# A change to a kernel

A Trainium2 kernel in raw Bass. Each change is traced through the code before it is run; then its result is given, and at the end why.

## The inputs

From the reference program:

~~~python
kernel_name = 'mk_gps_d2_gnn_r8_d6e15e'
~~~

The reference program's inputs, by name, type and shape:

~~~text
x: float32 [6250, 256]
src: int32 [200000]
dst: int32 [200000]
edge_type_8: int32 [200000]
L0_gnn_W: float32 [8, 256, 256]
L0_gnn_W_root: float32 [256, 256]
L0_gnn_bias: float32 [256]
L0_mix_Wqkv: float32 [256, 768]
L0_mix_Wproj: float32 [256, 256]
L0_mix_bproj: float32 [256]
L0_mix_ln_g: float32 [256]
L0_mix_ln_b: float32 [256]
L0_mix_Wg1: float32 [256, 64]
L0_mix_bg1: float32 [64]
L0_mix_Wg2: float32 [64, 256]
L0_mix_bg2: float32 [256]
L0_ffn_W_fx: float32 [256, 512]
L0_ffn_b_fx: float32 [512]
L0_ffn_W_x: float32 [256, 512]
L0_ffn_b_x: float32 [512]
L0_ffn_W_slice: float32 [64, 64]
L0_ffn_b_slice: float32 [64]
L0_ffn_W_q: float32 [64, 64]
L0_ffn_W_k: float32 [64, 64]
L0_ffn_W_v: float32 [64, 64]
L0_ffn_W_out: float32 [512, 256]
L0_ffn_b_out: float32 [256]
L0_ffn_temperature: float32 [1, 8, 1, 1]
L1_gnn_w_neigh: float32 [256, 256]
L1_gnn_w_self: float32 [256, 256]
L1_gnn_b_self: float32 [256]
L1_mix_Wqkv: float32 [1536, 256]
L1_mix_Wout: float32 [256, 512]
L1_mix_bout: float32 [256]
L1_ffn_router_w: float32 [8, 256]
L1_ffn_w1: float32 [8, 256, 256]
L1_ffn_b1: float32 [8, 256]
L1_ffn_w2: float32 [8, 256, 256]
L1_ffn_b2: float32 [8, 256]
~~~

## The kernel

This version passes the check below. Parts that the changes do not touch are left out, as marked.

~~~python
import concourse.bass as bass
from concourse import mybir
from contextlib import ExitStack
FP32 = mybir.dt.float32
BF16 = mybir.dt.bfloat16
I32 = mybir.dt.int32
U16 = mybir.dt.uint16
ALU = mybir.AluOpType
ACT = mybir.ActivationFunctionType
AX = mybir.AxisListType.X
P = 128
N = 6250
C = 256
KC = C // P
NT = -(-N // P)
# ... lines 16 to 18 left out
R = 8
ET = -(-E // P)
GRP = 4
G = -(-ET // GRP)
T = G * GRP
BPB = 4
NPR = -(-(G + NT - 1) // BPB) * BPB
# ... lines 26 to 31 left out
TB = -(-ET // P)
# ... lines 33 to 35 left out
PROWS = 80
SCAT = 20
# ... lines 38 to 46 stand in the diff
SPARE = NST - -(-2 * N // P)
REG = NE * CAPT + SPARE
OR = 6
def build(nc, x, src, dst, etype, gnn0_w, gnn0_root, gnn0_bias, mix_wqkv, mix_wq_t, mix_wproj, mix_bproj,
# ... lines 51 to 55 left out
    with ctx:
# ... lines 57 to 118 left out
        def sem(name):
            name = share.get(name, (name, 0))[0]
            if name not in sems:
                sems[name] = ctx.enter_context(nc.semaphore(name))
            return sems[name]
# ... lines 124 to 134 left out
        swt_d = dram("slice_weights_t", (NT, P, 512))
# ... lines 136 to 139 left out
        acc = sb("acc", [P, NT, C])
        idx_t = sb("idx_t", [P, TW], I32)
        dl_t = sb("dl_t", [P, (NPR + 4) * GRP])
# ... lines 143 to 154 left out
        ident = sb("ident", [P, P])
        identb = sb("identb", [P, P], BF16)
        iota = sb("iota", [P, P])
        ones = sb("ones", [P, P])
# ... lines 159 to 164 left out
        tri_b = sb("tri_b", [P, P], BF16)
        ones_b = sb("ones_b", [P, P], BF16)
# ... lines 167 to 170 left out
        bank = [ctx.enter_context(nc.psum_tensor(f"bank{i}", [P, 512], FP32)) for i in range(8)]
# ... lines 172 to 174 left out
            def take(self, cols, dt=FP32, parts=P):
                words_ = -(-cols // 2) if dt in (BF16, U16) else cols
                a = arena[0:parts, self.at:self.at + words_]
                self.at += words_
                assert self.at <= 30000, self.at
                return a if dt == FP32 else a.bitcast(dt)
        ar = Arena()
# ... lines 182 to 231 left out
        ar = Arena(sort_at)
# ... lines 233 to 235 left out
        ar = Arena()
# ... lines 237 to 263 left out
        after_norm0 = max(ar.at, 13400)
        ar = Arena(after_norm0)
        c_oh = [ar.take(GRP * P, BF16).rearrange("p (j n) -> p j n", j=GRP) for _ in range(CPT)]
        c_toh = [ar.take(GRP * R, BF16).rearrange("p (j n) -> p j n", j=GRP) for _ in range(CPT)]
        zerob = ar.take(512, BF16)
        ar = Arena(after_norm0)
# ... lines 270 to 275 stand in the diff
        oht = [ar.take(GRP * P, BF16) for _ in range(BPB)]
        wsel = [ar.take(GRP * 3 * R).rearrange("p (j k n) -> p j k n", j=GRP, k=3) for _ in range(2)]
# ... lines 278 to 280 left out
        ar = Arena(0)
# ... lines 282 to 290 left out
        ar = Arena(after_weights0)
# ... lines 292 to 306 left out
        ar = Arena()
# ... lines 308 to 342 left out
        f_sum = ar.take(4)
        f_rsum = ar.take(4)
# ... lines 345 to 351 stand in the diff
        a_veps = [ar.take(1) for _ in range(2)]
        a_rstd = [ar.take(1) for _ in range(2)]
# ... lines 354 to 358 left out
        a_sw = [ar.take(512) for _ in range(2)]
        a_swt = [ar.take(512) for _ in range(2)]
        after_a = ar.at
        ar = Arena(after_a)
# ... lines 363 to 366 left out
        ar = Arena()
# ... lines 368 to 371 left out
        w_rt = ar.take(KC * 8).rearrange("p (k n) -> p k n", k=KC)
# ... lines 373 to 378 left out
        kv_at = ar.at
        logits = ar.take(NT * 8).rearrange("p (t e) -> p t e", e=8)
        pick = [ar.take(NT * 8).rearrange("p (t e) -> p t e", e=8) for _ in range(2)]
# ... lines 382 to 389 stand in the diff
        r_nt = ar.take(8)
# ... lines 391 to 404 left out
        ar = Arena(kv_at)
# ... lines 406 to 419 left out
        ar = Arena(after_c)
        c_x3 = [ar.take(C) for _ in range(3)]
        c_x4t = [ar.take(C) for _ in range(2)]
# ... lines 423 to 427 left out
        ar = Arena(after_norm0)
# ... lines 429 to 434 left out
        x4 = [ar.take(C) for _ in range(XR)]
        ar = Arena(x4_at)
# ... lines 437 to 439 left out
        ar = Arena(after_c)
# ... lines 441 to 445 left out
        def upto(step, value):
            return sem(step), value + share.get(step, (step, 0))[1]
        def due(value):
            return not isinstance(value, int) or value > 0
        def alone(eng):
            eng.nop(nofuse=True)
        def node_tiles(eng):
            yield 0, 0, 0
            yield 1, 1, 0
            with eng.Fori(1, NT // 2) as i:
                yield 2 * i, 0, i
                yield 2 * i + 1, 1, i
            yield NT - 1, 0, NT // 2
# ... lines 459 to 464 left out
        def skewed(eng):
            none = (None, None, None)
# ... lines 467 to 472 left out
        def is_last(t):
            return isinstance(t, int) and t == NT - 1
        def rows_of(t):
            return LAST if is_last(t) else P
# ... lines 477 to 486 left out
        def tile(v, t):
            return v[t, :, :] if isinstance(t, int) else v[bass.ds(t, 1), :, :].rearrange("a p c -> (a p) c")
        def at(v, t):
            return v[:, t, :] if isinstance(t, int) else v[:, bass.ds(t, 1), :].rearrange("p a c -> p (a c)")
        def span(v, start, n):
            return v[:, start:start + n] if isinstance(start, int) else v[:, bass.ds(start, n)]
# ... lines 493 to 517 left out
        def staged(eng):
            def stages(u):
                return [(u - k, (u - k) % 2, (u - k) // 2) if 0 <= u - k < NT else (None, None, None) for k in range(3)]
            for u in range(4):
                yield stages(u)
            with eng.Fori(2, NT // 2) as i:
                yield [(2 * i, 0, i), (2 * i - 1, 1, i - 1), (2 * i - 2, 0, i - 1)]
                yield [(2 * i + 1, 1, i), (2 * i, 0, i), (2 * i - 1, 1, i - 1)]
            for u in range(NT - 1, NT + 2):
                yield stages(u)
# ... lines 528 to 533 stand in the diff
                yield w
        def load_indices(sp, pre, chunk, half):
            first = chunk * (RS * GRP)
            sp.dma_start(idx_s[:, RS * GRP * half:RS * GRP * (half + 1)], span(idx_t, first, RS * GRP)).then_inc(sem(f"{pre}_idx{half}"), 16)
# ... lines 538 to 556 left out
        def gather_rows(pool, pre, table):
            for i, n in chunks(pool):
                for h in range(n):
# ... lines 560 to 567 left out
                    for j in range(GRP):
                        k = GRP * h + j
                        at_ = C * (GRP * slot + j)
                        pool.indirect_dma_start(
                            out=ring[:, at_:at_ + C], out_offset=None, in_=table,
                            in_offset=bass.IndirectOffsetOnAxis(ap=idx_s[:, k:k + 1], axis=0),
# ... lines 574 to 577 left out
        def _(sp):
# ... lines 579 to 585 left out
            full = words[0:TB * P * P, :].rearrange("(b t e) o -> t b (e o)", t=P, e=P)
# ... lines 587 to 691 left out
            for i in expert_tiles(sp):
                at_ = windows(sp, i * SPB, SPB, tile_row, REG - 1)
# ... lines 694 to 706 left out
        def _(pool):
            pool.iota(iota_i, pattern=[[1, P]], base=0, channel_multiplier=0).then_inc(sem("iotas"), 1)
            pool.iota(col_i, pattern=[[0, 1]], base=0, channel_multiplier=1).then_inc(sem("iotas"), 1)
            pool.memset(ones[:, :], 1.0).then_inc(sem("const"), 1)
            pool.memset(mhalf[:, :], -0.5).then_inc(sem("const"), 1)
            pool.memset(e_pad, PAD_DST << 16).then_inc(sem("words_packed"), 1)
            pool.iota(pair_i, pattern=[[1, NPR + 4]], base=0, channel_multiplier=0).then_inc(sem("iotas"), 1)
            pool.memset(onesb, 1.0).then_inc(sem("table_pad"), 1)
            pool.memset(ones_b[:, :], 1.0).then_inc(sem("const"), 1)
# ... lines 716 to 724 left out
            with pool.If(unsorted > 0):
                pool.wait_ge(*upto("q_posi", 1))
                with pool.Fori(0, ECOLS // SCAT) as i:
                    pool.tensor_copy(q_islot, span(q_posi, i * SCAT, SCAT)).then_inc(sem("q_slots"), 1)
                    pool.tensor_copy(q_wslot, span(e_dst, i * SCAT, SCAT)).then_inc(sem("q_slots"), 1)
                    pool.wait_ge(*upto("q_slots", 2 * i + 2))
                    alone(pool)
                    for k in range(SCAT):
                        pool.indirect_dma_start(
                            out=words[0:E, :], out_offset=bass.IndirectOffsetOnAxis(ap=q_islot[:, k:k + 1], axis=0),
                            in_=q_wslot[:, k:k + 1], in_offset=None).then_inc(sem("q_scattered"), 16)
# ... lines 736 to 740 left out
            for t, s, n in node_tiles(pool):
# ... lines 742 to 746 left out
                pool.tensor_copy(at(acc, t), bias0_b).then_inc(sem("n0_init"), 1)
            pool.wait_ge(*upto("n0_gvar", 1))
            pool.tensor_tensor(grstd[:, :], grstd[:, :], mhalf[:, 0:1].broadcast_to([P, NT]), ALU.pow).then_inc(sem("n0_grstd"), 1)
# ... lines 750 to 753 left out
            gather_rows(pool, "g0", y_table)
            if phase_end(pool):
# ... lines 756 to 766 stand in the diff
            for t in range(NT):
                s = t % 2
                pool.wait_ge(*upto("f2_var", t + 1))
                pool.tensor_tensor(a_rstd[s], a_veps[s], mhalf[:, 0:1], ALU.pow).then_inc(sem("f2_rstd"), 1)
# ... lines 771 to 776 left out
            def scatter(t):
                if t % RB == 0:
                    pool.wait_ge(*upto("r_pos", t // RB + 1))
                r = rows_of(t)
# ... lines 781 to 797 stand in the diff
                for h in range(SPB):
                    pool.wait_ge(*upto("s_y", i * SPB + h + 1))
                    alone(pool)
# ... lines 801 to 804 left out
            for t in range(NT):
# ... lines 806 to 808 left out
                for k in range(2):
                    pool.indirect_dma_start(
                        out=o_y[t % OR][k][0:r, :], out_offset=None, in_=ys_d[:, :],
                        in_offset=bass.IndirectOffsetOnAxis(ap=posy[0:r, t, k:k + 1], axis=0)).then_inc(sem(f"o_in{t % OR}"), 16)
            phase_end(pool)
        @block.scalar
        def _(act):
            if phase_end(act):
                return
            for t, s, n in skewed(act):
                if s[0] is not None:
# ... lines 820 to 822 left out
                    for b_ in range(4):
                        act.wait_ge(*upto(f"n0_y_mm{b_}", t_ + 1))
                        act.activation(ysb[s_][:, 512 * b_:512 * b_ + 512], bank[b_][:, :], ACT.Copy).then_inc(sem("n0_y_act"), 1)
                if t[0] is not None:
# ... lines 827 to 832 left out
                    act.activation(xnt[s_], bank[4][:, 0:C], ACT.Copy).then_inc(sem("n0_xnt"), 1)
# ... lines 834 to 853 left out
            for i, m1, m2 in gather_bodies(act):
                groups = windows(act, i * BPB + BPB, BPB, grp, G - 1)
                for h in range(BPB):
# ... lines 857 to 859 left out
                    if m1 is not None and h == 1:
# ... lines 861 to 863 left out
                        act.activation(m_ek, bank[4][:, 0:C], ACT.Exp).then_inc(sem("m1_ek"), 1)
# ... lines 865 to 868 left out
                    if m1 is not None and h == 3:
# ... lines 870 to 872 left out
                        act.activation(hg, g_b, ACT.Gelu, scale=-1.0).then_inc(sem("m1_hg"), 1)
# ... lines 874 to 876 left out
                        act.activation(hgt, bank[4][0:64, C + 64:C + 64 + P], ACT.Copy).then_inc(sem("m1_hgt"), 1)
# ... lines 878 to 888 left out
                    if m2 is not None and h == 1:
# ... lines 890 to 893 left out
                        if not is_last(m2):
# ... lines 895 to 898 left out
                            load_queries(m2 + 1, LAST if isinstance(m2, int) and m2 == NT - 2 else P)
                    if m2 is not None and h == 2:
# ... lines 901 to 903 left out
                        act.activation(m_prt, bank[2][:, 0:C], ACT.Copy).then_inc(sem("m2_prt"), 1)
            act.wait_ge(*upto("m2_out", NT))
            act.dma_start(rows(xm_d, NT - 1), m_out).then_inc(sem("m2_st"), 16)
# ... lines 907 to 930 stand in the diff
                act.wait_ge(*upto("fs_max", j + 1))
                act.activation(f_s2[:, P * j:P * j + P], f_s[:, P * j:P * j + P], ACT.Exp, bias=f_max[:, j:j + 1],
                               scale=1.0, accum_out=f_sum[:, j:j + 1]).then_inc(sem("fs_exp"), 1)
            if phase_end(act):
                return
            for (t, s, n), (tb, sb_, nb), (t_, s_, n_) in stepped():
                if tb is not None:
                    act.wait_ge(*upto("f2_t", tb + 1))
                    if due(tb - 1):
                        act.wait_ge(*upto("f2_z_mm", tb - 1))
                        act.wait_ge(*upto(f"f2_xnt_out{sb_}", 16 * nb))
                    act.activation(a_xnt[sb_], bank[2][:, 0:C], ACT.Copy).then_inc(sem("f2_xnt"), 1)
                    act.wait_ge(*upto("f2_xnt", tb + 1))
                    act.dma_start(tile(xnt3_d, tb), a_xnt[sb_]).then_inc(sem(f"f2_xnt_out{sb_}"), 16)
                if t_ is not None:
# ... lines 946 to 948 left out
                    act.activation(k_z[s_], bank[3][:, 0:C], ACT.Copy).then_inc(sem("f2_z"), 1)
                if t is not None:
                    act.wait_ge(*upto("f2_x2", t + 1))
                    act.activation(acc[:, t, :], k_x2[s], ACT.Copy, scale=degm[:, t:t + 1]).then_inc(sem("f2_keep"), 1)
            for s in range(2):
# ... lines 954 to 962 stand in the diff
                            act.wait_ge(*upto("kv_ss", m1))
                        act.activation(k_sq[:, 0:512], bank[2][:, :], ACT.Square).then_inc(sem("kv_sqk"), 1)
                        act.wait_ge(*upto("kv_v_mm", m1 + 1))
                        act.activation(k_sq[:, 512:1024], bank[3][:, :], ACT.Square).then_inc(sem("kv_sqv"), 1)
                        if due(m1):
                            act.wait_ge(*upto("kv_dots_mm", m1))
                        act.activation(k_v, bank[3][:, :], ACT.Copy).then_inc(sem("kv_v"), 1)
# ... lines 970 to 981 left out
                    if m2 is not None and h == 2 and not is_last(m2):
                        act.wait_ge(*upto("kq_mm", m2 + 1))
                        alone(act)
# ... lines 985 to 991 stand in the diff
                        act.wait_ge(*upto("c_r_mm", t_ - 1))
                    act.activation(c_x4t[s_], bank[2][:, 0:C], ACT.Copy).then_inc(sem("c_x4t"), 1)
                if t is not None:
# ... lines 995 to 1005 stand in the diff
                act.wait_ge(*upto("s_h_mm", q + 1))
                if due(q - 2):
                    act.wait_ge(*upto("s_y_mm", q - 2))
                for f in range(KC):
                    bias = b1_c[:, bass.ds(ex, 1), f:f + 1].rearrange("p a k -> p (a k)")
                    act.activation(s_h[s][f], bank[2 + s][:, P * f:P * f + P], ACT.Gelu, bias=bias).then_inc(sem("s_h"), 1)
            act.wait_ge(*upto("w_moe_in", 64))
            for i in expert_tiles(act):
                ex = windows(act, i * SPB + 1, SPB + 1, tile_exp, NE - 1)
                for h in range(SPB):
# ... lines 1016 to 1019 left out
                    act.activation(s_w1[h % 3], own, ACT.Copy).then_inc(sem("s_w1"), 1)
# ... lines 1021 to 1025 left out
        def _(dve):
            step = [0]
            def chain(ins):
                step[0] += 1
                ins.then_inc(sem("dve_chain"), 1)
                dve.wait_ge(sem("dve_chain"), step[0])
# ... lines 1032 to 1154 left out
            def variance(pre, src_, st, mv_, ve, t, ready):
                dve.wait_ge(*upto(*ready))
                alone(dve)
                dve.bn_stats(st, src_).then_inc(sem(pre + "_st"), 1)
                dve.wait_ge(*upto(pre + "_st", t + 1))
                alone(dve)
                dve.bn_aggr(mv_, st).then_inc(sem(pre + "_ag"), 1)
                dve.wait_ge(*upto(pre + "_ag", t + 1))
                dve.tensor_scalar(ve, mv_[:, 1:2], EPS, None, ALU.add).then_inc(sem(pre + "_var"), 1)
            def one_hots(v, wide, values, g):
                return dve.tensor_tensor(v, iota[:, 0:wide].unsqueeze(1).broadcast_to([P, GRP, wide]),
                                         span(values, g * GRP, GRP).unsqueeze(2).broadcast_to([P, GRP, wide]), ALU.is_equal)
# ... lines 1167 to 1216 left out
            rest = cnt[:, :, :]
            for k in range(3):
                part = rc3[:, :, R * k:R * k + R]
                chain(dve.tensor_copy(part, rest))
                if k < 2:
                    chain(dve.tensor_copy(rc_part, part))
                    chain(dve.tensor_tensor(rc_rest, rest, rc_part, ALU.subtract))
                    rest = rc_rest
# ... lines 1225 to 1351 left out
            dve.tensor_copy(bx3, bx_c.unsqueeze(2).broadcast_to([P, 4, 3])).then_inc(sem("rtemp"), 1)
# ... lines 1353 to 1357 left out
            for k in range(KC):
                dve.tensor_tensor(heads(w_log[:, k, :]), heads(bank[k][:, :]), rtemp_b.unsqueeze(2).broadcast_to([P, 8, 64]), ALU.mult).then_inc(sem("w_log"), 1)
            chain(dve.tensor_tensor(b_log, bank[3][0:3, :], bslice8, ALU.add))
# ... lines 1361 to 1367 stand in the diff
                    if due(t_ - 1):
                        dve.wait_ge(*upto("f1_lg", t_ - 1))
                    dve.tensor_reduce(a_max[s_], heads(lg[:, :]), AX, ALU.max).then_inc(sem("f1_mx"), 1)
                    dve.wait_ge(*upto("f1_mx", t_ + 1))
# ... lines 1372 to 1389 stand in the diff
                    dve.wait_ge(*upto("f1_sm", t_ + 1))
                    dve.reciprocal(a_rsum[s_], a_sum[s_]).then_inc(sem("f1_rs"), 1)
                    dve.wait_ge(*upto("f1_rs", t_ + 1))
                    if due(t_ - 1):
                        dve.wait_ge(*upto("f1_swt_mm", t_ - 1))
                        dve.wait_ge(*upto("f1_u_mm", t_ - 1))
                    dve.tensor_tensor(heads(a_sw[s_]), heads(a_ex[s_]), a_rsum[s_].unsqueeze(2).broadcast_to([P, 8, 64]), ALU.mult).then_inc(sem("f1_sw"), 1)
            four = range(4)
            blk = lambda v, j: v[:, P * j:P * j + P]
            dve.wait_ge(*upto("f1_u_mm", NT))
# ... lines 1400 to 1434 left out
            for (t, s, n), (t_, s_, n_), _ in stepped():
                if t_ is not None:
# ... lines 1437 to 1439 left out
                    dve.tensor_scalar(a_xn[s_][:, 0:C], k_x2[s_], a_mv[s_][:, 0:1], a_rstd[s_], ALU.subtract, ALU.mult).then_inc(sem("f2_xn"), 1)
                if t is not None:
# ... lines 1442 to 1445 left out
                    dve.tensor_tensor(k_x2[s], acc[:, t, :], bank[s][:, 0:C], ALU.add).then_inc(sem("f2_x2"), 1)
# ... lines 1447 to 1458 stand in the diff
                chain(dve.tensor_scalar(kv_mean[:, k, :], kv_mean[:, k, :], 1.0 / 64, None, ALU.mult))
                dve.tensor_tensor(heads(w_kv1[:, k, :], 16), heads(w_kv1[:, k, :], 16),
                                  kv_mean[:, k, :].unsqueeze(2).broadcast_to([P, 16, 64]), ALU.subtract).then_inc(sem("w_kv"), 1)
            def keys_values(m, h, k):
# ... lines 1463 to 1493 left out
                if (h, k) == (3, 4):
# ... lines 1495 to 1501 left out
                    dve.tensor_tensor(heads(k_kn), heads(bank[2][:, :]), k_rs.unsqueeze(2).broadcast_to([P, 8, 64]), ALU.mult).then_inc(sem("kv_kn"), 1)
# ... lines 1503 to 1515 left out
            def add_own(m, h, added):
# ... lines 1517 to 1520 left out
                if h == 2:
                    dve.wait_ge(*upto("kq_mm", m + 1))
                    dve.wait_ge(*upto("g1_add", added))
                    dve.scalar_tensor_tensor(at(acc, m), bank[6][:, 0:C], col(degm, m), at(acc, m), ALU.mult, ALU.add).then_inc(sem("kq_add"), 1)
                    dve.wait_ge(*upto("kq_add", m + 1))
            for i, m1, m2 in gather_bodies(dve):
                ws = sum_windows(i)
# ... lines 1528 to 1534 stand in the diff
                    add_sum("g1", g - 1, ws[h], (h + 3) % BPB)
# ... lines 1536 to 1544 left out
            chain(dve.tensor_scalar(tri_b[:, :], iota[:, :], pcol[:, 0:1], None, ALU.is_gt))
            chain(dve.tensor_scalar(desc8, iota[:, 0:8], -1.0, 8.0, ALU.mult, ALU.add))
            chain(dve.tensor_scalar(base8, iota[:, 0:8], float(CAPT * P), None, ALU.mult))
            row8 = iota[:, 0:8]
            chain(dve.tensor_tensor(upto8, row8.unsqueeze(1).broadcast_to([P, 8, 8]), row8.unsqueeze(2).broadcast_to([P, 8, 8]), ALU.is_le))
# ... lines 1550 to 1561 stand in the diff
                    dve.wait_ge(*upto("r_exp", b_ + 1))
                    chain(dve.tensor_reduce(rb[1], ra[1], AX, ALU.add))
                    chain(dve.reciprocal(rb[1], rb[1]))
                    chain(dve.tensor_tensor(ra[0], ra[1], each(rb[1]), ALU.mult))
                if part in (2, 4):
                    k, probs = (0, ra[0]) if part == 2 else (1, ra[1])
                    chain(dve.tensor_reduce(rb[3 + k], probs, AX, ALU.max))
                    chain(dve.tensor_tensor(ra[2], probs, each(rb[3 + k]), ALU.is_ge))
                    chain(dve.tensor_tensor(ra[2], ra[2], desc, ALU.mult))
                if part in (3, 5):
                    k = 0 if part == 3 else 1
                    chain(dve.tensor_reduce(rb[2], ra[2], AX, ALU.max))
                    chain(dve.tensor_tensor(pick[k][:, sl, :], desc, each(rb[2]), ALU.is_equal))
# ... lines 1575 to 1590 stand in the diff
                        chain(dve.tensor_copy(pos[:, sl, k], posf[:, sl, k]))
                    chain(dve.tensor_tensor(rb[5], rb[3], rb[4], ALU.add))
                    chain(dve.tensor_scalar(rb[5], rb[5], 1e-12, None, ALU.max))
# ... lines 1594 to 1606 stand in the diff
                if tb is not None:
                    dve.wait_ge(*upto("c_x3", tb + 1))
                    dve.bn_stats(c_stats[sb_], c_x3[tb % 3]).then_inc(sem("c_st"), 1)
                    dve.wait_ge(*upto("c_st", tb + 1))
# ... lines 1611 to 1623 stand in the diff
            dve.wait_ge(*upto("r_count_mm", 1))
            chain(dve.tensor_tensor(zero_row[:, :], bank[5][0:1, 0:8], base8[0:1, :], ALU.add))
# ... lines 1626 to 1638 left out
            dve.tensor_tensor(tile_row[:, :], r_row, iota[0:1, 0:NST], ALU.add).then_inc(sem("r_tiles"), 1)
# ... lines 1640 to 1677 left out
        def _(pe):
            mm = pe.matmul
            def transposes(dst_, src_, n_=KC):
                for k in range(n_):
                    last = pe.transpose(dst_[:, P * k:P * k + P], src_[:, P * k:P * k + P], ident[:, :])
                return last
# ... lines 1684 to 1892 left out
            mm(bank[2][:, 0:8], ones[0:1, :], rtemp_r, start=True, stop=True).then_inc(sem("wl_mm"), 1)
            for j in range(4):
# ... lines 1895 to 1907 stand in the diff
                    pe.wait_ge(*upto("f1_xnt", t + 1))
# ... lines 1909 to 1926 stand in the diff
                for j in range(4):
                    last = pe.transpose(bank[k][:, P * j:P * j + P], f_u[:, j, P * k:P * k + P], ident[:, :])
# ... lines 1929 to 1962 left out
            for (t, s, n), (tb, sb_, nb), (t_, s_, n_) in stepped():
# ... lines 1964 to 1971 left out
                if tb is not None:
                    pe.wait_ge(*upto("f2_xn", tb + 1))
# ... lines 1974 to 2033 left out
            for i, m1, m2 in gather_bodies(pe):
                groups = windows(pe, i * BPB, BPB, grp, G - 1)
                for h in range(BPB):
                    g = i * BPB + h
                    pe.wait_ge(*upto("g1_oh", g + 1))
# ... lines 2039 to 2046 left out
                return
            def ranks(b_):
# ... lines 2049 to 2078 stand in the diff
                return
            def rows_in(q, h, back):
# ... lines 2081 to 2150 left out
~~~

## The check

Each version is built for the chip and then run in the instruction-level simulator with its race detector on. The run must end, and the outputs must be finite and agree with the reference within bounds. A version can fail by a data race, a semaphore race, a deadlock, NaN or inf, wrong values, a read of memory that it has not written, or a refusal by the build. The simulator fills memory that was never written with NaN and refuses most reads of bytes that still belong to an earlier tile.

## Change 1, to the kernel above

~~~diff
--- before.py
+++ after.py
@@ -38,9 +38,9 @@
 PAD_DST = 8191
 EPS = 1e-5
 NE = 8
-RB = 7
-NBT = NT // RB
-XR = 3 * RB
+RB = 5
+NBT = -(-NT // RB)
+XR = 4 * RB
 CAPT = -(-N // P) + 1
 NST = (2 * N + NE * (P - 1)) // P
 SPB = 15
@@ -270,6 +270,7 @@
         ring = ar.take(RS * GRP * C)
         idx_s = ar.take(CH * GRP, I32)
         oh = [ar.take(GRP * P).rearrange("p (j n) -> p j n", j=GRP) for _ in range(4)]
+        off_sq = [ar.take(GRP * P).rearrange("p (j n) -> p j n", j=GRP) for _ in range(2)]
         woh = [ar.take(GRP * P).rearrange("p (j n) -> p j n", j=GRP) for _ in range(2)]
         drow = [ar.take(GRP * P, U16) for _ in range(BPB)]
         tohb = [ar.take(GRP * R, BF16).rearrange("p (j n) -> p j n", j=GRP) for _ in range(BPB)]
@@ -345,7 +346,7 @@
         f_at = ar.take(512)
         f_ost = ar.take(512)
         a_xin = [ar.take(C) for _ in range(2)]
-        a_xn = [ar.take(C + 1) for _ in range(2)]
+        a_xn = [ar.take(C + 1) for _ in range(4)]
         a_xnt = [ar.take(C) for _ in range(2)]
         a_stats = [ar.take(6) for _ in range(2)]
         a_mv = [ar.take(2) for _ in range(2)]
@@ -382,8 +383,8 @@
         picked = ar.take(NT * 8, BF16).rearrange("p (t e) -> p t e", e=8)
         seen = ar.take((NBT + 1) * 8, BF16).rearrange("p (b e) -> p b e", e=8)
         seen_f = ar.take(8)
-        ra = [ar.take(RB * 8).rearrange("p (t e) -> p t e", e=8) for _ in range(3)]
-        rb = [ar.take(RB) for _ in range(6)]
+        r_all = [ar.take(RB * 8).rearrange("p (t e) -> p t e", e=8) for _ in range(3)]
+        r_each = [ar.take(RB) for _ in range(6)]
         desc8 = ar.take(8)
         base8 = ar.take(8)
         upto8 = ar.take(64).rearrange("p (e j) -> p e j", j=8)
@@ -528,6 +529,10 @@
         def stepped():
             for u in range(NT + 2):
                 yield [(u - k, (u - k) % 2, (u - k) // 2) if 0 <= u - k < NT else (None, None, None) for k in range(3)]
+        def deep():
+            none = (None, None, None)
+            for u in range(NT + 3):
+                yield [(u - k, (u - k) % 2, (u - k) // 2) if 0 <= u - k < NT else none for k in range(4)]
         def target_windows(eng):
             yield 0
             with eng.Fori(1, NT) as w:
@@ -756,11 +761,11 @@
                 return
             for v in (wsl_bd, wq_bd, wk_bd, wv_bd):
                 pool.memset(v, 0.0).then_inc(sem("bd_zeroed"), 1)
-            for s in range(2):
+            for s in range(4):
                 pool.memset(a_xn[s][:, C:C + 1], 1.0).then_inc(sem("a_ones"), 1)
-            for t, s, n in node_tiles(pool):
+            for t in range(NT):
+                s = t % 2
                 pool.wait_ge(*upto("f1_var", t + 1))
-                alone(pool)
                 pool.tensor_tensor(a_rstd[s], a_veps[s], mhalf[:, 0:1], ALU.pow).then_inc(sem("f1_rstd"), 1)
             if phase_end(pool):
                 return
@@ -781,17 +786,17 @@
                 for k in range(2):
                     pool.indirect_dma_start(
                         out=xs_d[:, :], out_offset=bass.IndirectOffsetOnAxis(ap=pos[0:r, t, k:k + 1], axis=0),
-                        in_=x4[t % XR][0:r, :], in_offset=None).then_inc(sem(f"x4_out{t // RB % 3}"), 16)
-            for _, (t, s, n), (t_, s_, n_) in stepped():
+                        in_=x4[t % XR][0:r, :], in_offset=None).then_inc(sem(f"x4_out{t // RB % 4}"), 16)
+            for _, (t, s, n), _, (td, sd, nd) in deep():
                 if t is not None:
                     pool.wait_ge(*upto("c_var", t + 1))
                     pool.tensor_tensor(c_rstd[s], c_veps[s], mhalf[:, 0:1], ALU.pow).then_inc(sem("c_rstd"), 1)
-                if t_ is not None and t_ >= RB + 5:
-                    scatter(t_ - RB - 5)
-            for t in range(NT - RB - 5, NT):
+                if td is not None and td >= RB + 3:
+                    scatter(td - RB - 3)
+            for t in range(NT - RB - 3, NT):
                 scatter(t)
-            for j in range(3):
-                pool.wait_ge(*upto(f"x4_out{j}", 16 * 2 * RB * len(range(j, NBT, 3))))
+            for j in range(4):
+                pool.wait_ge(*upto(f"x4_out{j}", 16 * 2 * sum(min(RB, NT - RB * b_) for b_ in range(j, NBT, 4))))
             if phase_end(pool):
                 return
             for i in expert_tiles(pool):
@@ -907,24 +912,25 @@
             act.wait_ge(*upto("m2_st", 16 * NT))
             if phase_end(act):
                 return
-            for _, (t, s, n), (t_, s_, n_) in staged(act):
-                if t is not None:
-                    act.wait_ge(*upto("f1_t", t + 1))
-                    if due(t - 1):
-                        act.wait_ge(*upto("f1_l_mm", t - 1))
-                    act.activation(a_xnt[s], bank[0][:, 0:C], ACT.Copy).then_inc(sem("f1_xnt"), 1)
+            for _, (tb, sb_, nb), (t_, s_, n_), (td, sd, nd) in deep():
+                if td is not None:
+                    act.wait_ge(*upto("f1_swt_mm", td + 1))
+                    if due(td - 1):
+                        act.wait_ge(*upto(f"f1_swt_out{sd}", 16 * nd))
+                    act.activation(a_swt[sd], bank[3][:, :], ACT.Copy).then_inc(sem("f1_swt"), 1)
+                if tb is not None:
+                    act.wait_ge(*upto("f1_t", tb + 1))
+                    if due(tb - 1):
+                        act.wait_ge(*upto("f1_l_mm", tb - 1))
+                    act.activation(a_xnt[sb_], bank[0][:, 0:C], ACT.Copy).then_inc(sem("f1_xnt"), 1)
                 if t_ is not None:
                     act.wait_ge(*upto("f1_lg", t_ + 1))
                     if due(t_ - 1):
                         act.wait_ge(*upto("f1_sw", t_ - 1))
                     act.activation(a_ex[s_], a_lg[s_], ACT.Exp).then_inc(sem("f1_ex"), 1)
-                    act.wait_ge(*upto("f1_swt_mm", t_ + 1))
-                    if due(16 * n_):
-                        act.wait_ge(*upto(f"f1_swt_out{s_}", 16 * n_))
-                    act.activation(a_swt[s_], bank[3][:, :], ACT.Copy).then_inc(sem("f1_swt"), 1)
-                    act.wait_ge(*upto("f1_swt", t_ + 1))
-                    alone(act)
-                    act.dma_start(tile(swt_d, t_), a_swt[s_]).then_inc(sem(f"f1_swt_out{s_}"), 16)
+                if td is not None:
+                    act.wait_ge(*upto("f1_swt", td + 1))
+                    act.dma_start(tile(swt_d, td), a_swt[sd]).then_inc(sem(f"f1_swt_out{sd}"), 16)
             for s in range(2):
                 act.wait_ge(*upto(f"f1_swt_out{s}", 16 * (NT // 2 + 1 - s)))
             for j in range(4):
@@ -954,9 +960,22 @@
                 act.wait_ge(*upto(f"f2_xnt_out{s}", 16 * (NT // 2 + 1 - s)))
             if phase_end(act):
                 return
+            def targets1(g, h):
+                sq = off_sq[h % 2]
+                if due(g - 1):
+                    act.wait_ge(*upto("g1_oh", g - 1))
+                for j in range(GRP):
+                    act.activation(sq[:, j, :], iota[:, :], ACT.Square, scale=-1.0, bias=span(dl_t, g * GRP + j, 1)).then_inc(sem("g1_sq"), 1)
+                act.wait_ge(*upto("g1_sq", GRP * (g + 1)))
+                if due(g - 3):
+                    act.wait_ge(*upto("g1_sum_mm", g - 3))
+                act.activation(oh[h], sq, ACT.Relu, scale=-1.0, bias=ones[:, 0:1]).then_inc(sem("g1_oh"), 1)
             act.dma_start(k_xnt, tile(xnt3_d, 0)).then_inc(sem("kv_in"), 16)
+            targets1(0, 0)
+            targets1(1, 1)
             for i, m1, m2 in gather_bodies(act):
                 for h in range(BPB):
+                    targets1(i * BPB + h + 2, (h + 2) % BPB)
                     if m1 is not None and h == 0:
                         act.wait_ge(*upto("kv_k_mm", m1 + 1))
                         if due(m1):
@@ -985,7 +1004,7 @@
                         act.dma_start(k_xnt, tile(xnt3_d, m2 + 1)).then_inc(sem("kv_in"), 16)
             if phase_end(act):
                 return
-            for (t, s, n), _, (t_, s_, n_) in stepped():
+            for (t, s, n), _, (t_, s_, n_), (td, sd, nd) in deep():
                 if t_ is not None:
                     act.wait_ge(*upto("c_x4_t", t_ + 1))
                     if due(t_ - 1):
@@ -995,11 +1014,11 @@
                     if due(t - 2):
                         act.wait_ge(*upto("c_x34", t - 2))
                     act.activation(c_x3[t % 3], acc[:, t, :], ACT.Copy, scale=rdeg[:, t:t + 1]).then_inc(sem("c_x3"), 1)
-                if t_ is not None and t_ >= RB and t_ % RB == 1:
-                    act.wait_ge(*upto("r_exp_in", t_ // RB))
-                    act.activation(ra[1], ra[0], ACT.Exp).then_inc(sem("r_exp"), 1)
+                if td is not None and td >= RB and td % RB == 0:
+                    act.wait_ge(*upto("r_exp_in", td // RB))
+                    act.activation(r_all[1], r_all[0], ACT.Exp).then_inc(sem("r_exp"), 1)
             act.wait_ge(*upto("r_exp_in", NBT))
-            act.activation(ra[1], ra[0], ACT.Exp).then_inc(sem("r_exp"), 1)
+            act.activation(r_all[1], r_all[0], ACT.Exp).then_inc(sem("r_exp"), 1)
             if phase_end(act):
                 return
             def activate(q, s, ex):
@@ -1361,7 +1380,13 @@
             chain(dve.tensor_tensor(heads(b_log), heads(b_log), rtemp_b[0:3, :].unsqueeze(2).broadcast_to([3, 8, 64]), ALU.mult))
             split3(b_log3, b_log, part3).then_inc(sem("w_log"), 1)
             split3(bout3, bout_r, part3[:, 0:C]).then_inc(sem("w_log"), 1)
-            for (t, s, n), (tb, sb_, nb), (t_, s_, n_) in staged(dve):
+            for (t, s, n), (tb, sb_, nb), (t_, s_, n_), _ in deep():
+                if tb is not None:
+                    dve.wait_ge(*upto("f1_rstd", tb + 1))
+                    if due(tb - 3):
+                        dve.wait_ge(*upto("f1_t", tb - 3))
+                        dve.wait_ge(*upto("f1_u_mm", tb - 3))
+                    dve.tensor_scalar(a_xn[tb % 4][:, 0:C], acc[:, tb, :], a_mv[sb_][:, 0:1], a_rstd[sb_], ALU.subtract, ALU.mult).then_inc(sem("f1_xn"), 1)
                 if t_ is not None:
                     lg = bank[1 + s_]
                     dve.wait_ge(*upto("f1_l_mm", t_ + 1))
@@ -1372,18 +1397,12 @@
                     if due(t_ - 1):
                         dve.wait_ge(*upto("f1_ex", t_ - 1))
                     dve.tensor_tensor(heads(a_lg[s_]), heads(lg[:, :]), a_max[s_].unsqueeze(2).broadcast_to([P, 8, 64]), ALU.subtract).then_inc(sem("f1_lg"), 1)
-                if tb is not None:
-                    dve.wait_ge(*upto("f1_rstd", tb + 1))
-                    if due(tb - 1):
-                        dve.wait_ge(*upto("f1_t", tb - 1))
-                        dve.wait_ge(*upto("f1_u_mm", tb - 1))
-                    dve.tensor_scalar(a_xn[sb_][:, 0:C], at(acc, tb), a_mv[sb_][:, 0:1], a_rstd[sb_], ALU.subtract, ALU.mult).then_inc(sem("f1_xn"), 1)
                 if t is not None:
                     dve.wait_ge(*upto(f"f1_in{s}", 16 * (n + 1)))
                     if due(t - 1):
                         dve.wait_ge(*upto("f1_xn", t - 1))
-                    dve.scalar_tensor_tensor(at(acc, t), at(acc, t), 0.0, a_xin[s], ALU.max, ALU.add).then_inc(sem("f1_x1"), 1)
-                    variance("f1", at(acc, t), a_stats[s], a_mv[s], a_veps[s], t, ("f1_x1", t + 1))
+                    dve.scalar_tensor_tensor(acc[:, t, :], acc[:, t, :], 0.0, a_xin[s], ALU.max, ALU.add).then_inc(sem("f1_x1"), 1)
+                    variance("f1", acc[:, t, :], a_stats[s], a_mv[s], a_veps[s], t, ("f1_x1", t + 1))
                 if t_ is not None:
                     dve.wait_ge(*upto("f1_ex", t_ + 1))
                     dve.tensor_reduce(a_sum[s_], heads(a_ex[s_]), AX, ALU.add).then_inc(sem("f1_sm"), 1)
@@ -1447,12 +1466,6 @@
                     variance("f2", k_x2[s], a_stats[s], a_mv[s], a_veps[s], t, ("f2_x2", t + 1))
             if phase_end(dve):
                 return
-            def targets1(g, h):
-                if due(g - 3):
-                    dve.wait_ge(*upto("g1_sum_mm", g - 3))
-                one_hots(oh[h], P, dl_t, g).then_inc(sem("g1_oh"), 1)
-            targets1(0, 0)
-            targets1(1, 1)
             dve.wait_ge(*upto("w_kv_in", 16))
             for k in range(KC):
                 chain(dve.tensor_reduce(kv_mean[:, k, :], heads(w_kv1[:, k, :], 16), AX, ALU.add))
@@ -1528,7 +1541,6 @@
                 for h in range(BPB):
                     g = i * BPB + h
                     beside = (lambda k: None) if m1 is None else (lambda k: keys_values(m1, h, k))
-                    targets1(g + 2, (h + 2) % BPB)
                     beside(0)
                     beside(1)
                     beside(2)
@@ -1550,12 +1562,15 @@
             chain(dve.memset(seen[:, 0, :], 0.0))
             chain(dve.memset(picked[:, NT - 1, :], 0.0))
             def route(b_, part):
-                sl = slice(RB * b_, RB * b_ + RB)
-                big = [P, RB, 8]
+                nt = min(RB, NT - RB * b_)
+                sl = slice(RB * b_, RB * b_ + nt)
+                big = [P, nt, 8]
+                ra = [v[:, 0:nt, :] for v in r_all]
+                rb = [v[:, 0:nt] for v in r_each]
                 each = lambda v: v.unsqueeze(2).broadcast_to(big)
                 desc = desc8.unsqueeze(1).broadcast_to(big)
                 if part == 0:
-                    dve.wait_ge(*upto("c_r", RB * b_ + RB))
+                    dve.wait_ge(*upto("c_r", RB * b_ + nt))
                     chain(dve.tensor_reduce(rb[0], logits[:, sl, :], AX, ALU.max))
                     dve.tensor_tensor(ra[0], logits[:, sl, :], each(rb[0]), ALU.subtract).then_inc(sem("r_exp_in"), 1)
                 if part == 1:
@@ -1575,16 +1590,16 @@
                 if part == 3:
                     chain(dve.scalar_tensor_tensor(ra[1], pick[0][:, sl, :], -2.0, ra[0], ALU.mult, ALU.add))
                 if part == 5:
-                    full = RB if b_ < NBT - 1 else RB - 1
+                    full = nt if b_ < NBT - 1 else nt - 1
                     whole = slice(RB * b_, RB * b_ + full)
                     chain(dve.tensor_tensor(picked[:, whole, :], pick[0][:, whole, :], pick[1][:, whole, :], ALU.add))
-                    if full < RB:
+                    if full < nt:
                         chain(dve.tensor_tensor(picked[0:LAST, NT - 1, :], pick[0][0:LAST, NT - 1, :], pick[1][0:LAST, NT - 1, :], ALU.add))
                     chain(dve.tensor_reduce(seen_f, picked[:, sl, :].rearrange("p t e -> p e t"), AX, ALU.add))
                     dve.tensor_tensor(seen[:, b_ + 1, :], seen[:, b_, :], seen_f, ALU.add).then_inc(sem("r_sel"), 1)
                 if part == 6:
                     dve.wait_ge(*upto("r_rank_mm", b_ + 1))
-                    chain(dve.tensor_tensor(ra[0], bank[4][:, 0:8 * RB].rearrange("p (t e) -> p t e", e=8), base8.unsqueeze(1).broadcast_to(big), ALU.add))
+                    chain(dve.tensor_tensor(ra[0], bank[4][:, 0:8 * nt].rearrange("p (t e) -> p t e", e=8), base8.unsqueeze(1).broadcast_to(big), ALU.add))
                     for k in range(2):
                         chain(dve.tensor_tensor(ra[2], ra[0], pick[k][:, sl, :], ALU.mult))
                         chain(dve.tensor_reduce(posf[:, sl, k], ra[2], AX, ALU.add))
@@ -1594,13 +1609,13 @@
                     chain(dve.reciprocal(rb[5], rb[5]))
                     chain(dve.tensor_tensor(cw[:, sl, 0], rb[3], rb[5], ALU.mult))
                     dve.tensor_tensor(cw[:, sl, 1], rb[4], rb[5], ALU.mult).then_inc(sem("r_pos"), 1)
-            for (t, s, n), (tb, sb_, nb), (t_, s_, n_) in stepped():
+            for (t, s, n), (tb, sb_, nb), (t_, s_, n_), (td, sd, nd) in deep():
                 if t_ is not None:
                     dve.wait_ge(*upto("c_rstd", t_ + 1))
                     if due(t_ - 1):
                         dve.wait_ge(*upto("c_x4_t", t_ - 1))
                     if t_ >= XR and t_ % RB == 0:
-                        dve.wait_ge(*upto(f"x4_out{t_ // RB % 3}", 16 * 2 * RB * (t_ // XR)))
+                        dve.wait_ge(*upto(f"x4_out{t_ // RB % 4}", 16 * 2 * RB * (t_ // XR)))
                     dve.tensor_scalar(x4[t_ % XR], c_x3[t_ % 3], c_mv[s_][:, 0:1], c_rstd[s_], ALU.subtract, ALU.mult).then_inc(sem("c_xn"), 1)
                     dve.wait_ge(*upto("c_xn", t_ + 1))
                     dve.tensor_tensor(at(acc, t_), c_x3[t_ % 3], x4[t_ % XR], ALU.add).then_inc(sem("c_x34"), 1)
@@ -1611,13 +1626,14 @@
                     dve.bn_aggr(c_mv[sb_], c_stats[sb_]).then_inc(sem("c_ag"), 1)
                     dve.wait_ge(*upto("c_ag", tb + 1))
                     dve.tensor_scalar(c_veps[sb_], c_mv[sb_][:, 1:2], EPS, None, ALU.add).then_inc(sem("c_var"), 1)
-                if t_ is not None:
-                    dve.wait_ge(*upto("c_r_mm", t_ + 1))
-                    dve.tensor_copy(at(logits, t_), bank[3][:, 0:8]).then_inc(sem("c_r"), 1)
-                    if t_ >= RB:
-                        for part in ((0,), (1, 2), (3, 4), (5,), (6,), (), ())[t_ % RB]:
-                            route(t_ // RB - 1, part)
-            for part in range(RB):
+                if td is not None:
+                    dve.wait_ge(*upto("c_r_mm", td + 1))
+                    dve.tensor_copy(at(logits, td), bank[3][:, 0:8]).then_inc(sem("c_r"), 1)
+                    for b_ in range(NBT):
+                        after = td - min(RB * b_ + RB, NT) + 1
+                        for part in ((0,), (1, 2, 3), (4, 5), (6,))[after] if 0 <= after < 4 else ():
+                            route(b_, part)
+            for part in range(1, 7):
                 route(NBT - 1, part)
             each8 = lambda v: v.unsqueeze(1).broadcast_to([P, 8, 8])
             eachi = lambda v: v[0:1, :].unsqueeze(1).broadcast_to([1, NST, 8])
@@ -1895,13 +1911,27 @@
                 last = mm(bank[3][0:3, P * j:P * j + P], bx3[:, j, :], wsl_bd, start=True, stop=True)
             last.then_inc(sem("wl_mm"), 1)
             pe.wait_ge(*upto("w_log", 4))
-            pe.wait_ge(*upto("a_ones", 2))
-            for _, (t, s, n), (t_, s_, n_) in staged(pe):
+            pe.wait_ge(*upto("a_ones", 4))
+            for _, (t, s, n), _, (t_, s_, n_) in deep():
+                if t_ is not None:
+                    pe.wait_ge(*upto("f1_sw", t_ + 1))
+                    if due(t_):
+                        pe.wait_ge(*upto("f1_swt", t_))
+                    for j in range(4):
+                        last = pe.transpose(bank[3][:, P * j:P * j + P], a_sw[s_][:, P * j:P * j + P], ident[:, :])
+                    last.then_inc(sem("f1_swt_mm"), 1)
                 if t is not None:
                     pe.wait_ge(*upto("f1_xn", t + 1))
                     if due(t):
                         pe.wait_ge(*upto("f1_xnt", t))
-                    transposes(bank[0], a_xn[s]).then_inc(sem("f1_t"), 1)
+                    transposes(bank[0], a_xn[t % 4]).then_inc(sem("f1_t"), 1)
+                if t_ is not None:
+                    r = rows_of(t_)
+                    for j in range(4):
+                        last = mm(bank[4 + j][:, 0:257], a_sw[s_][0:r, P * j:P * j + P], a_xn[t_ % 4][0:r, :],
+                                  start=t_ == 0, stop=is_last(t_), skip_group_check=True)
+                    last.then_inc(sem("f1_u_mm"), 1)
+                if t is not None:
                     if due(t - 1):
                         pe.wait_ge(*upto("f1_lg", t - 1))
                     mm(bank[1 + s][:, :], ones_b[0:3, :], b_log3, start=True, stop=False)
@@ -1909,18 +1939,6 @@
                     for k in range(KC):
                         last = mm(bank[1 + s][:, :], a_xnt[s][:, P * k:P * k + P], w_log[:, k, :], start=False, stop=k == KC - 1)
                     last.then_inc(sem("f1_l_mm"), 1)
-                if t_ is not None:
-                    r = rows_of(t_)
-                    pe.wait_ge(*upto("f1_sw", t_ + 1))
-                    if due(t_):
-                        pe.wait_ge(*upto("f1_swt", t_))
-                    for j in range(4):
-                        last = pe.transpose(bank[3][:, P * j:P * j + P], a_sw[s_][:, P * j:P * j + P], ident[:, :])
-                    last.then_inc(sem("f1_swt_mm"), 1)
-                    for j in range(4):
-                        last = mm(bank[4 + j][:, 0:257], a_sw[s_][0:r, P * j:P * j + P], a_xn[s_][0:r, :],
-                                  start=isinstance(t_, int) and t_ == 0, stop=is_last(t_), skip_group_check=True)
-                    last.then_inc(sem("f1_u_mm"), 1)
             blk = lambda v, j: v[:, P * j:P * j + P]
             pe.wait_ge(*upto("fs_u", 4))
             for k in range(KC):
@@ -2049,30 +2067,31 @@
                 pe.wait_ge(*upto("r_sel", b_ + 1))
                 if due(b_):
                     pe.wait_ge(*upto("r_pos", b_))
-                at_ = bank[4][:, 0:8 * RB]
-                mm(at_, tri_b[:, :], picked[:, RB * b_:RB * b_ + RB, :].rearrange("p t e -> p (t e)"), start=True, stop=False)
+                nt = min(RB, NT - RB * b_)
+                at_ = bank[4][:, 0:8 * nt]
+                mm(at_, tri_b[:, :], picked[:, RB * b_:RB * b_ + nt, :].rearrange("p t e -> p (t e)"), start=True, stop=False)
                 if b_:
-                    mm(at_.rearrange("p (t e) -> p t e", e=8), ones_b[:, :], seen[:, b_, :].unsqueeze(1).broadcast_to([P, RB, 8]), start=False, stop=False)
-                for j in range(RB - 1):
-                    left = RB - 1 - j
-                    last = mm(bank[4][:, 8 * (j + 1):8 * RB].rearrange("p (t e) -> p t e", e=8), ones_b[:, :],
-                              picked[:, RB * b_ + j, :].unsqueeze(1).broadcast_to([P, left, 8]), start=False, stop=j == RB - 2)
+                    mm(at_.rearrange("p (t e) -> p t e", e=8), ones_b[:, :], seen[:, b_, :].unsqueeze(1).broadcast_to([P, nt, 8]), start=False, stop=False)
+                for j in range(nt - 1):
+                    left = nt - 1 - j
+                    last = mm(bank[4][:, 8 * (j + 1):8 * nt].rearrange("p (t e) -> p t e", e=8), ones_b[:, :],
+                              picked[:, RB * b_ + j, :].unsqueeze(1).broadcast_to([P, left, 8]), start=False, stop=j == nt - 2)
                 last.then_inc(sem("r_rank_mm"), 1)
-            for (t, s, n), (tb, sb_, nb), (t_, s_, n_) in stepped():
+            for _, _, (t_, s_, n_), (td, sd, nd) in deep():
+                if td is not None:
+                    pe.wait_ge(*upto("c_x4t", td + 1))
+                    if due(td):
+                        pe.wait_ge(*upto("c_r", td))
+                    for k in range(KC):
+                        last = mm(bank[3][:, 0:8], c_x4t[sd][:, P * k:P * k + P], w_rt[:, k, :], start=k == 0, stop=k == KC - 1)
+                    last.then_inc(sem("c_r_mm"), 1)
                 if t_ is not None:
                     pe.wait_ge(*upto("c_xn", t_ + 1))
                     if due(t_):
                         pe.wait_ge(*upto("c_x4t", t_))
                     transposes(bank[2], x4[t_ % XR]).then_inc(sem("c_x4_t"), 1)
-                if t_ is not None:
-                    pe.wait_ge(*upto("c_x4t", t_ + 1))
-                    if due(t_):
-                        pe.wait_ge(*upto("c_r", t_))
-                    for k in range(KC):
-                        last = mm(bank[3][:, 0:8], c_x4t[s_][:, P * k:P * k + P], w_rt[:, k, :], start=k == 0, stop=k == KC - 1)
-                    last.then_inc(sem("c_r_mm"), 1)
-                    if t_ >= RB and t_ % RB == 4:
-                        ranks(t_ // RB - 1)
+                if td is not None and td >= RB + 2 and td % RB == 2:
+                    ranks(td // RB - 1)
             ranks(NBT - 1)
             mm(bank[5][:, 0:8], ones_b[:, :], seen[:, NBT, :], start=True, stop=True).then_inc(sem("r_count_mm"), 1)
             if phase_end(pe):
~~~

### Trace

1. Hunks in order.
- Constants: NT = 49, so RB = 5, NBT = 10 (last batch has 4 tiles), XR = 20.
- `off_sq`: two new 512-word buffers. `a_xn`: two slots become four.
- `ra`/`rb` become `r_all`/`r_each`, sliced per batch.
- `deep()`: a static four-stage schedule.
- Pool: four `a_ones` memsets, a static rstd loop, scatter distance, four `x4_out` semaphores.
- ACT f1: swt moves to stage 3.
- ACT g1: `targets1` moves here from DVE, with a new `g1_sq`.
- ACT c: Exp over `r_all` whole.
- DVE: f1 order, `targets1` gone, `route` with `nt`, new part placement.
- PE: f1 swt/u at stage 3, `ranks` with `nt`, router matmul at stage 3.

2. Does `a_xn[tb % 4]` get overwritten early? DVE at tb = 4 waits `f1_t` 1 and `f1_u_mm` 1; tile 0 was the slot's last user. At tb = 48 it waits 45, covering tile 44. PE reads `a_xn[t_ % 4]` for tile t_ after `f1_sw`, which follows that tile's xn. Column 256 is set by four memsets, and `pe.wait_ge(*upto("a_ones", 4))` covers all four.

3. f1 banks. bank[0]: PE waits `f1_xnt` >= t before the transposes. bank[1+s]: tile t needs `f1_lg` >= t-1, so tile t-2 has been read. bank[3]: PE waits `f1_swt` >= t_, so tile t_-1 has been copied. Banks 4 to 7 start at t_ == 0 and stop at 48.

4. Does f1 cycle? At u = 10, DVE xn of tile 9 needs `f1_u_mm` 6, from PE trip 8. DVE then needs l_mm of tile 8, from PE trip 9, which needs xnt of tile 8 from ACT trip 9. ACT trip 9 needs f1_t of tile 8 from PE trip 9 and swt_mm of tile 6 from the start of that trip; the latter needs `f1_sw` of tile 6, the end of DVE trip 8. Every edge points backward or to an earlier place in the same trip.

5. Small f1 buffers. `a_swt[sd]` at td = 2 waits `f1_swt_out0` 16, tile 0's store; td = 48 waits 384, the first 24 even tiles. The tail wants 400 and 384, for 25 and 24 stores. `a_rstd[s]`: Pool's `f1_var` t+1 follows DVE's wait on `f1_xn` t-1, so tile t-2 has been read. `a_sw` waits swt_mm and u_mm at t_-1. `a_xnt` waits l_mm tb-1. The SP loads are left out.

6. `targets1` on ACT. Square gives (dl - iota)^2 and Relu gives max(0, 1 - sq): 1 on equality, 0 for other integers. The bias is a [P,1] FP32 operand, which the Trainium skill allows as a pointer operand on ACTIVATE. `off_sq[h % 2]`: g and h share parity because BPB = 4, and `g1_oh` g-1 covers the Relu of group g-2. `g1_sq` 4(g+1) is right for four increments per group. `oh[h]` waits `g1_sum_mm` g-3, past group g-4. The largest g stays at NPR+1 inside the NPR+4 groups of `dl_t`; who fills the tail is left out.

7. Can ACT and PE block each other in g1? ACT at (i,h) needs the sums of group g-2; PE at (i,h) needs `g1_oh` g+1, issued by ACT two steps before. ACT issues targets before its kv work, so the printed waits run backward. PE's kv order is left out. No DVE wait on `g1_oh` is printed.

8. Space. `off_sq` adds 1024 words above `after_norm0`, `a_xn` adds 514, and x4 shrinks by 256. RS and CH are left out, so the total against `assert self.at <= 30000` cannot be formed.

9. Route schedule. Batch 0: after = 0 at td = 4 runs part 0 (`r_exp_in` 1); td = 5 runs parts 1 to 3; td = 6 runs 4 and 5; td = 7 runs 6. ACT at td = 5 waits `r_exp_in` 1. PE ranks(0) at td = 7 waits `r_sel` 1, set at td = 6; DVE part 6 waits `r_rank_mm` 1 in the same trip, and PE needs only `c_xn` of tile 8, issued earlier in that DVE trip. Batch 8 uses td = 44 to 47; batch 9 has part 0 at 48 and the rest after the loop. ACT exps: td = 5, 10, ..., 45 are nine, plus the final one: ten.

10. Scatter. Pool at td = 8 does scatter(0) after `r_pos` 1, set at td = 7. x4 reuse: t_ = 20 waits `x4_out0` 160, tiles 0 to 4, scattered at td 8 to 12 while DVE is at td 19. t_ = 45 waits `x4_out1` 320, batches 1 and 5. The final totals are 15, 14, 10 and 10 tiles; batch 9's four tiles are counted by min(RB, NT - RB*b_). Batch 4 cannot feed semaphore 0 before batch 0 has landed, since its x4 slots are written after that wait.

11. Short last batch. sl = 45:49, and views `ra`, `rb` are 0:4. `full` = 3, then tile 48 takes its LAST rows. `ranks` uses columns 0:32 with three carry matmuls, the last at j = 2 with stop. Part 6 reads `0:8 * nt`, the same width.

12. What does the final `act.activation(r_all[1], r_all[0], ACT.Exp)` read? All five tiles, though batch 9 wrote only four. Tile 4 holds what batch 8's part 6 left: bank[4] + base8, with base8 = e * 50 * 128, up to 44800. These bytes are written, and ordered by `r_exp_in` 10. Exp overflows to inf in `r_all[1][:, 4, :]`. Does anything read it? Batch 9 uses `v[:, 0:nt, :]`, so no printed line does. The inf is certain but dead; the stated check demands finite outputs.

13. c-phase matmul order. PE td: `c_x4t` td+1 comes from ACT's previous trip, and `c_r` td from DVE's previous trip. c_x4t[s_] is rewritten after `c_r_mm` t_-1, so tile t_-2 is consumed. c_x3 reuse waits `c_x34` t-2. DVE's `c_r_mm` td+1 is met by PE in the same trip. No cycle appears.

14. Weighing. The semaphore counts, slot reuse and trip order close. What remains open is the dead inf of step 12, which would fail the version only if intermediates are policed, plus the unseen share map and arena totals. The riskiest new access that matters is the four-slot `a_xn`, closed by `dve.wait_ge(*upto("f1_u_mm", tb - 3))`. The forecast is a pass, with the overflow in Exp as the main rival.

Verdict before the run: it passes the check (chance of passing: 62 in 100).

### Result

The version produced NaN or inf.

~~~text
NonfiniteError: dt.float32@arena_set+6816:[[30000, 128], [1, 40]]_acted has 1024 nonfinite elements, 20%
~~~

## Trying a fix

Step 12 found this: the 40 columns are RB * 8, and 1024 elements are 128 partitions by 8 experts, 20% or tile 4 of five, overflowed by the final Exp. The repair must limit that Exp to the last batch's four tiles; no other batch is short.

~~~diff
--- before.py
+++ after.py
@@ -1019,5 +1019,6 @@
                     act.activation(r_all[1], r_all[0], ACT.Exp).then_inc(sem("r_exp"), 1)
             act.wait_ge(*upto("r_exp_in", NBT))
-            act.activation(r_all[1], r_all[0], ACT.Exp).then_inc(sem("r_exp"), 1)
+            tail = NT - RB * (NBT - 1)
+            act.activation(r_all[1][:, 0:tail, :], r_all[0][:, 0:tail, :], ACT.Exp).then_inc(sem("r_exp"), 1)
             if phase_end(act):
                 return
~~~

The tail is 49 - 45 = 4, exactly the tiles that part 0 of batch 9 wrote, so Exp sees logits minus their maximum and stays finite. The stale tile 4 has no later reader. Semaphore counts and space are unchanged. The nine Exps inside the loop belong to full batches. The remaining risk is a later fault that the stop hid, in the last batch's ranks, the final scatters or the expert phase; it looks small. Chance of passing: 89 in 100.

The patched version passed the check.

The run confirms that narrowing the final Exp to the slots batch 9 wrote removes the overflow, and that no second fault stood behind it in this check; the patched version was not run on a chip. The patch cures the fault: the infs are no longer computed. It adds no wait and gives up no overlap or part of the change. The printed code shows no other place to mend.

## Why change 1 failed

The deciding rule comes from the message: a non-finite result of an activation fails the run, whether or not it is read. By the printed code the inf is dead, since batch 9 reads `r_all[1]` only through `0:nt`, so only the checker objects. The same unsliced Exp stood in the passing kernel, where RB = 7 divides 49 and every batch filled all slots.

The trace in hindsight. Step 12 reached the fault: "Exp overflows to inf in `r_all[1][:, 4, :]`", "certain but dead". Step 14 rightly said it "would fail the version only if intermediates are policed", but then went wrong in forecasting a pass. That assumed, unchecked, that only outputs count. The check names "NaN or inf" among the failures without limiting it to outputs, so a dead intermediate can count, and an event called certain should have ranked above a pass.

Step 12's "up to 44800" is the base alone; the ranks come on top. For expert 0 the base is 0, so the overflow there rests on the rank, which the step did not work out; the run showed it there too. Recounted, the batch schedule in step 9 (part 6 of batch 8 at td = 47, ten Exps) and the scatter totals in step 10 (15, 14, 10, 10) hold.

To carry over. When a batch size stops dividing the tile count, check that every engine's operation on the shared batch buffers is narrowed for the short batch, or that it stays finite on the stale slots and nothing uses what it gives there. An activation on stale slots that yields inf fails this check even if nothing reads the result.
